# A change to a kernel

A Trainium2 kernel in raw Bass. Each change is traced through the code before it is run; then its result is given, and at the end why.

## The inputs

From the reference program:

~~~python
kernel_name = 'mk_xattn_ffn_d2_seqx_r4_0dbe17'
~~~

The reference program's inputs, by name, type and shape:

~~~text
x: float32 [8, 256, 512]
ctx_2048: float32 [8, 256, 512]
mask_SxS2_bc0: bool [256, 256]
mask_BxS2_bk0: bool [8, 256]
L0_xattn_Wq: float32 [512, 512]
L0_xattn_bq: float32 [512]
L0_xattn_Wk: float32 [128, 512]
L0_xattn_bk: float32 [128]
L0_xattn_Wv: float32 [128, 512]
L0_xattn_bv: float32 [128]
L0_xattn_Wo: float32 [512, 512]
L0_xattn_bo: float32 [512]
L0_ffn_w1: float32 [2048, 512]
L0_ffn_g1: float32 [512]
L0_ffn_w2: float32 [2048, 512]
L0_ffn_g2: float32 [512]
L0_ffn_w3: float32 [512, 2048]
L0_ffn_g3: float32 [2048]
L1_xattn_gamma: float32 []
L1_ffn_w_gate_up: float32 [4096, 512]
L1_ffn_w_down: float32 [512, 2048]
~~~

## The kernel

This version passes the check below. Parts that the changes do not touch are left out, as marked.

~~~python
from contextlib import ExitStack
from itertools import islice
import concourse.bass as bass
from concourse import mybir
ALU = mybir.AluOpType
ACT = mybir.ActivationFunctionType
AX = mybir.AxisListType
F32 = mybir.dt.float32
BF16 = mybir.dt.bfloat16
U8 = mybir.dt.uint8
P = 128
BATCH, SEQ, D = 8, 256, 512
TOKENS = BATCH * SEQ
DC = D // P
ST = SEQ // P
HEADS, GROUPS, HD = 32, 8, 16
SHARE = HEADS // GROUPS
# ... lines 18 to 26 left out
DMA = 16
QJ = 4
# ... lines 29 to 34 left out
def need(engine, semaphore, value):
    if isinstance(value, int) and value <= 0:
        return
    engine.wait_ge(semaphore, value)
# ... lines 39 to 43 left out
    def __init__(self, engine, semaphore, base=0, steps=None):
        self.engine, self.semaphore, self.base, self.steps, self.count = engine, semaphore, base, steps, 0
# ... lines 46 to 49 left out
def build_masked_attention(nc, io, keep, x_in, x_out):
# ... lines 51 to 59 left out
    MAXES = (0, 0, 2, 2, 3, 3, 3, 3)
    with ExitStack() as ctx:
        sb = lambda name, shape, dt: ctx.enter_context(nc.sbuf_tensor(name, shape, dt))
        ones_row = sb("ones_row", [P, P], BF16)
        xz = sb("a_xz", [P, ST, D], F32)
        xr = sb("a_xr", [P, ST, D], F32)
# ... lines 66 to 74 left out
        c_lo = sb("a_ctx_lo", [P, DC, SEQ], BF16)
        k_hi = sb("a_k_hi", [P, SEQ], BF16)
        k_lo = sb("a_k_lo", [P, SEQ], BF16)
# ... lines 78 to 98 stand in the diff
        m2 = sb("a_max_split", [P, 2, MU, QJ], BF16)
        m_t = sb("a_max_t", [2 * MU, QJ * P], BF16)
        tern = sb("a_tern_stage", [P, 2, 3, TU], F32)
        part = sb("a_abs_sums", [P, ROUNDS, 3], F32)
        tot = sb("a_abs_total", [P, 3], F32)
# ... lines 104 to 116 stand in the diff
        stage = keep["w123t"][:].rearrange("p j n -> p (j n)").bitcast(F32)[:, 0:W]
        wcol, at = {}, 0
        for name, n in PARTS:
# ... lines 120 to 122 left out
        def weight(half, name):
# ... lines 124 to 132 left out
        def place(tile, j):
            half = j % (QJ // ST)
            return tile[half * QI:(half + 1) * QI, j // (QJ // ST), :]
        @block.sync
        def _(sp):
            def inputs(n):
                need(sp, s["zt_done"], n)
                for j in range(QJ):
                    sp.dma_start(place(xz, j), rows(x_in, n, j)).then_inc(s["xz_loaded"], DMA)
                need(sp, s["ctx_split"], 2 * n)
                sp.dma_start(cf[:], io["ctx_t"][:, n * SEQ:(n + 1) * SEQ].rearrange("(c p) t -> p c t", p=P))\
                    .then_inc(s["ctx_loaded"], DMA)
# ... lines 145 to 200 left out
            for b in range(BATCH):
# ... lines 202 to 210 left out
                for j in range(QJ):
                    sp.wait_ge(s["x_updated"], ST * b + j // (QJ // ST) + 1)
                    sp.dma_start(rows(x_out, b, j), place(xr, j)).then_inc(s["stored"], DMA)
            sp.wait_ge(s["stored"], BATCH * QJ * DMA)
        @block.gpsimd
        def _(pool):
            g = nc.gpsimd
            g.memset(keep["ident_bf"][:], 0.0).then_inc(s["ident"], 1)
            g.memset(keep["ident"][:], 0.0).then_inc(s["ident"], 1)
            pool.wait_ge(s["ident"], 2)
            for m in (keep["ident_bf"], keep["ident"]):
                g.affine_select(out=m[:], in_=m[:], compare_op=ALU.not_equal, fill=1.0, base=0,
                                pattern=[[-1, P]], channel_multiplier=1).then_inc(s["ident"], 1)
            g.memset(keep["half"][:], -0.5).then_inc(s["ident"], 1)
            pool.wait_ge(s["ident"], 5)
            def inputs(n):
                pool.wait_ge(s["ctx_loaded"], (n + 1) * DMA)
                need(pool, s["kv_proj"], n)
                g.tensor_copy(c_hi[:], cf[:]).then_inc(s["ctx_split"], 1)
                pool.wait_ge(s["ctx_split"], 2 * n + 1)
                g.tensor_tensor(c_lo[:], cf[:], c_hi[:], ALU.subtract).then_inc(s["ctx_split"], 1)
            def scales(n):
                pool.wait_ge(s["stats_done"], 2 * ST * (n + 1))
                need(pool, s["z_ready"], ST * n)
                g.tensor_scalar(ve[:], mv[:, :, 1], LN_EPS, None, ALU.add).then_inc(s["rstd_done"], 1)
                pool.wait_ge(s["rstd_done"], 2 * n + 1)
                g.tensor_tensor(rstd[:], ve[:], keep["half"][:, 0:ST], ALU.pow).then_inc(s["rstd_done"], 1)
                pool.wait_ge(s["rstd_done"], 2 * n + 2)
# ... lines 239 to 257 stand in the diff
            g.memset(keep["round"][:], ROUND).then_inc(s["ident"], 1)
# ... lines 259 to 278 stand in the diff
                name = ORDER[i]
                act.wait_ge(s[name], DMA)
                act.activation(keep["w_hi"][:, cols[name]], stage[:, cols[name]], ACT.Copy).then_inc(s["w_hi"], 1)
            def normalise(n):
                act.wait_ge(s["shift_done"], ST * (n + 1))
                act.wait_ge(s["xz_loaded"], (n + 1) * QJ * DMA)
                need(act, s["zt_done"], n)
                for t in range(ST):
# ... lines 287 to 316 stand in the diff
                    act.wait_ge(s["kv_proj"], n + 1)
                    need(act, s["k_out"], n * 3 * DMA)
                    act.activation(k_hi[:], X[:, 0, 0:SEQ], ACT.Identity, bias=keep["bk"][:]).then_inc(s["k_hi"], 1)
                if b is not None:
                    out_high(b, DC - 1)
                if n == 0:
                    normalise(1)
                if n is not None:
                    need(act, s["q_out"], n * 6 * DMA)
                    for half in range(2):
                        act.wait_ge(s["q_proj"], 2 * n + half + 1)
                        for c in range(2):
                            last = act.activation(q_hi[:, half, :, c, :],
                                                  X[:, 1 - half, c * SEQ:(c + 1) * SEQ].rearrange("p (j i) -> p j i", j=QJ),
                                                  ACT.Identity, bias=keep["bq"][:, 2 * half + c:2 * half + c + 1])
                        last.then_inc(s["q_hi"], 1)
            def load_piece(r):
                if r < 2 * ROUNDS:
                    need(act, s["tern_used"], 3 * (r - 1))
                    column = (r % ROUNDS) * TU
                    act.dma_start(tern[:, r % 2], io["w123"].rearrange("p (j n) -> p j n", j=3)[:, :, column:column + TU])\
                        .then_inc(s["tern_loaded"], DMA)
            def third(r, j):
                act.wait_ge(s["tern_loaded"], (r + 1) * DMA)
# ... lines 341 to 348 left out
            def exponentials(b, e):
                g = e // 2
                need(act, s["pv_done"], GROUPS * b + g - 1)
                for jj in range(2):
                    u = 2 * e + jj
                    act.wait_ge(s["score_units"], 4 * GROUPS * b + u + 1)
                    act.activation(pr[:, e % 4, :, jj * P:(jj + 1) * P].rearrange("p r (a i) -> p a r i", a=2),
                                   B[:, u % 2, :].rearrange("p (a r i) -> p a r i", a=2, r=SHARE), ACT.Exp,
                                   scale=HD ** -0.5).then_inc(s["exp_done"], 1)
# ... lines 358 to 375 stand in the diff
            split_weight(2)
            load_piece(0)
# ... lines 378 to 394 left out
        def _(dve):
            v = nc.vector
            def inputs(n):
                dve.wait_ge(s["xz_loaded"], (n + 1) * QJ * DMA)
                need(dve, s["shift_done"], ST * n)
                need(dve, s["z_ready"], ST * n)
                for t in range(ST):
                    v.bn_stats(bn[:, t, :], xz[:, t, :]).then_inc(s["stats_done"], 1)
                for t in range(ST):
                    dve.wait_ge(s["stats_done"], 2 * ST * n + ST + t)
                    v.bn_aggr(mv[:, t, :], bn[:, t, :]).then_inc(s["stats_done"], 1)
            def split_weight(i):
                name = ORDER[i]
# ... lines 408 to 428 stand in the diff
                    for c in range(2):
                        k = 2 * half + c
                        last = v.scalar_tensor_tensor(out=q_lo[:, half, :, c, :],
                                                      in0=X[:, 1 - half, c * SEQ:(c + 1) * SEQ].rearrange("p (j i) -> p j i", j=QJ),
                                                      scalar=keep["bq"][:, k:k + 1], in1=q_hi[:, half, :, c, :],
                                                      op0=ALU.add, op1=ALU.subtract)
# ... lines 435 to 447 stand in the diff
                    dve.wait_ge(s["k_hi"], n + 1)
# ... lines 449 to 465 stand in the diff
                    constants()
                if n is not None:
                    queries_low(n)
                if b is not None:
                    dve.wait_ge(s["bo_added"], ST * (b + 1))
                    for t in range(ST):
                        dve.wait_ge(s["o_proj"], ST * b + t + 1)
                        v.tensor_tensor(xr[:, t, :], X[:, 2 + t, :], xr[:, t, :], ALU.add).then_inc(s["x_updated"], 1)
            def reduce_unit(n, u):
                dve.wait_ge(s["max_units"], MU * n + u + 1)
                v.tensor_reduce(negm[:, u, :], X[:, 2 * (u % 2):2 * (u % 2) + 2, :].rearrange("p a (j k) -> p (a j) k", k=SEQ),
                                AX.X, ALU.max, negate=True).then_inc(s["max_done"], 1)
            def split_max(n):
                dve.wait_ge(s["max_done"], MU * (n + 1))
                v.tensor_scalar(nanm[:], negm[:], -0.1 * MASKED, 3e38, ALU.is_gt, ALU.mult).then_inc(s["m_fix"], 1)
                dve.wait_ge(s["m_fix"], 2 * n + 1)
                v.scalar_tensor_tensor(out=fixm[:], in0=nanm[:], scalar=10.0, in1=negm[:], op0=ALU.mult,
                                       op1=ALU.add).then_inc(s["m_fix"], 1)
                dve.wait_ge(s["m_fix"], 2 * n + 2)
                need(dve, s["mt_done"], n)
                v.tensor_copy(m2[:, 0], fixm[:]).then_inc(s["m_split"], 1)
                dve.wait_ge(s["m_split"], 2 * n + 1)
                v.tensor_tensor(m2[:, 1], fixm[:], m2[:, 0], ALU.subtract).then_inc(s["m_split"], 1)
# ... lines 489 to 505 stand in the diff
                            v.tensor_scalar(keep["w123t"][:, j, (r - ROUNDS) * TU:(r - ROUNDS + 1) * TU], tern[:, r % 2, j, :],
                                            ROUND, ROUND, ALU.add, ALU.subtract).then_inc(s["tern_used"], 1)
                if more:
                    split_max(b + 1)
                if b == TOTAL_AT:
                    dve.wait_ge(s["tern_used"], 3 * ROUNDS)
                    v.tensor_reduce(tot[:], part[:].rearrange("p r j -> p j r"), AX.X, ALU.add).then_inc(s["total"], 1)
                    dve.wait_ge(s["total"], 2)
                    v.tensor_scalar(sc[:, 0, :], TOT, 1.0 / (D * FF), None, ALU.mult).then_inc(s["total"], 1)
# ... lines 515 to 551 left out
            v.tensor_scalar(pad_bias, pad_u8.rearrange("b (o k) -> b o k", o=1).broadcast_to([BATCH, GROUPS, SEQ]),
                            MASKED, None, ALU.mult).then_inc(s["constants"], 1)
            split_weight(0)
            split_weight(1)
            v.tensor_scalar(mask_b, mask_u8, MASKED, None, ALU.mult).then_inc(s["constants"], 1)
            dve.wait_ge(s["ident"], 3)
            v.tensor_copy(qs[0][0:QI].rearrange("p h (j i) -> p (h j) i", i=QI),
                          keep["ident_bf"][0:QI, 0:QI].rearrange("p (o i) -> p o i", o=1)
                          .broadcast_to([QI, HEADS * QJ, QI])).then_inc(s["constants"], 1)
# ... lines 561 to 572 left out
        def _(pe):
            halves = (("w_hi", 0), ("w_hi", 1), ("w_lo", 0))
            def transpose_max(m):
                pe.wait_ge(s["m_split"], 2 * (m + 1))
                for j in range(QJ):
# ... lines 578 to 593 stand in the diff
                    if m is not None:
                        pe.wait_ge(s["max_done"], MU * (m + 1))
                    for t in range(ST):
                        for c in range(DC):
                            dst = X[:, 2 + c // 2, (c % 2) * SEQ + t * P:(c % 2) * SEQ + (t + 1) * P]
# ... lines 599 to 605 stand in the diff
                    pe.wait_ge(s["total"], 1)
                    pe.matmul(TOT, keep["ones"][:], tot[:], start=True, stop=True).then_inc(s["total"], 1)
                    pe.wait_ge(s["total"], 3)
                if n is not None:
# ... lines 610 to 614 left out
                    for k in range(DC):
                        for i, (h, lo) in enumerate(halves):
                            pe.matmul(X[:, 0, 0:SEQ], w[h, "wk"][:, k, :], (c_lo if lo else c_hi)[:, k, :],
                                      start=(k == 0 and i == 0), stop=(k == DC - 1 and i == 2))
                    for t in range(ST):
                        for k in range(DC):
                            for i, (h, lo) in enumerate(halves):
                                last = pe.matmul(X[:, 0, SEQ + t * P:SEQ + (t + 1) * P],
                                                 (c_lo if lo else c_hi)[:, k, t * P:(t + 1) * P], w[h, "wv"][:, k, :],
# ... lines 624 to 630 stand in the diff
                        pe.wait_ge(s["mt_copied"], m + 1)
                    if n == 0:
                        pe.wait_ge(s["w_lo"], 3)
                    for half in range(2):
                        if half:
                            pe.wait_ge(s["v_ready"], n + 1)
                        for c in range(2):
                            o = (2 * half + c) * P
                            for k in range(DC):
                                for i, (h, lo) in enumerate(halves):
                                    last = pe.matmul(X[:, 1 - half, c * SEQ:(c + 1) * SEQ], w[h, "wq"][:, k, o:o + P],
                                                     (zt_lo if lo else zt_hi)[:, k, :],
                                                     start=(k == 0 and i == 0), stop=(k == DC - 1 and i == 2))
                        last.then_inc(s["q_proj"], 1)
                if b is not None:
                    for t in range(ST):
                        if b + 1 < BATCH:
                            first_scores(b + 1, t)
                        if t == 0:
                            pe.wait_ge(s["o_lo"], DC * (b + 1))
                            if b == 0:
                                pe.wait_ge(s["w_lo"], 4)
                            if n is None:
                                pe.wait_ge(s["x_updated"], ST * b)
# ... lines 655 to 659 left out
                        last.then_inc(s["o_proj"], 1)
            def max_unit(n, u):
                par, grp = n % 2, u // 2
                if u == 0:
                    pe.wait_ge(stacked[par], (n // 2 + 1) * 3 * DMA)
                    need(pe, s["x_updated"], ST * (n - 1))
                    if n == 0:
                        pe.wait_ge(s["constants"], 7)
                        pe.wait_ge(s["q_lo"], 4)
                    if n == 1:
                        pe.wait_ge(s["same1"], 2)
                if u >= 2:
                    pe.wait_ge(s["max_done"], MU * n + u - 1)
                for j in range(QJ):
                    last = pe.matmul(X[:, 2 * (u % 2) + j // 2, (j % 2) * SEQ:(j % 2 + 1) * SEQ],
                                     qflat[par][0:K_MAX, 2 * u * SEQ + j * P:2 * u * SEQ + (j + 1) * P],
                                     ks[par][0:K_MAX, j, grp, :], start=True, stop=True)
                last.then_inc(s["max_units"], 1)
            def score_unit(b, e, jj):
                par, grp, kt, u = b % 2, e // 2, e % 2, 2 * e + jj
                queries = qflat[par][0:K_ALL, SHARE * grp * SEQ:SHARE * (grp + 1) * SEQ]\
                    .rearrange("p (c j n) -> p c j n", c=2, j=QJ)
                need(pe, s["exp_done"], 4 * GROUPS * b + u - 1)
                for a in range(2):
                    j = 2 * jj + a
                    last = pe.matmul(B[:, u % 2, a * SEQ:(a + 1) * SEQ], ks[par][0:K_ALL, j, grp, kt * P:(kt + 1) * P],
# ... lines 686 to 705 stand in the diff
                    pe.wait_ge(s["shift_loaded"], (b + 1) * DMA)
                for jj in range(2):
                    score_unit(b, kt, jj)
            def attend(b):
                for g in range(GROUPS):
                    units = list(range(sum(MAXES[:g]), sum(MAXES[:g + 1]))) if b + 1 < BATCH else []
# ... lines 712 to 723 stand in the diff
                    weigh(b, g)
            pe.wait_ge(s["ident"], 5)
            project(0, None, None)
            project(1, None, None)
            for u in range(MU):
                max_unit(0, u)
# ... lines 730 to 735 left out
def build_ternary_ffn(nc, io, keep, x_in, x_out):
# ... lines 737 to 746 left out
    with ExitStack() as ctx:
        sb = lambda name, shape, dt: ctx.enter_context(nc.sbuf_tensor(name, shape, dt))
# ... lines 749 to 812 left out
        def _(pool):
            g = nc.gpsimd
            def x_chain(p):
# ... lines 816 to 823 left out
                link(2, g.tensor_tensor(cx[:, 1, :], cx[:, 0, :], keep["half"][:, 0:2], ALU.pow))
# ... lines 825 to 828 left out
                link(6, g.tensor_tensor(cx[:, 5, :], cx[:, 4, :], keep["half"][:, 0:2], ALU.pow))
# ... lines 830 to 833 left out
                spread = [cx[:, k, :].rearrange("p (t o) -> p t o", o=1).broadcast_to([P, 2, 2]) for k in (6, 7)]
# ... lines 835 to 853 left out
                link(2, g.tensor_tensor(ch[:, 1:2], ch[:, 0:1], keep["half"][:, 0:1], ALU.pow))
# ... lines 855 to 1088 left out
def build_sequence_attention(nc, io, keep, x_in, x_out):
    QT = D // P
    MQ = 4 * QT
    EG = 2 * QT
    RING = 5
    with ExitStack() as ctx:
        sb = lambda name, shape, dt: ctx.enter_context(nc.sbuf_tensor(name, shape, dt))
# ... lines 1096 to 1111 left out
        pr = sb("c_probs", [P, 2, 4, D], F32)
# ... lines 1113 to 1115 left out
        os_sb = sb("c_out_sums", [P, 2, 2, D], F32)
        r16 = sb("c_sums_recip", [P, 16], F32)
        rb = sb("c_recip_rows", [P, D], F32)
# ... lines 1119 to 1121 left out
        OS = ctx.enter_context(nc.psum_tensor("c_psOS", [P, 2, 2, 512], F32))
# ... lines 1123 to 1214 left out
        def _(pool):
# ... lines 1216 to 1220 left out
            def inputs(n):
                need(pool, s["stats_done"], 2 * ST * (n + 1))
                need(pool, s["z_ready"], ST * n)
                g.tensor_scalar(ve[:], mv[:, :, 1], LN_EPS, None, ALU.add).then_inc(s["ve_done"], 1)
                pool.wait_ge(s["ve_done"], 2 * n + 1)
                g.tensor_tensor(rstd[:], ve[:], keep["half"][:, 0:ST], ALU.pow).then_inc(s["ve_done"], 1)
                pool.wait_ge(s["ve_done"], 2 * n + 2)
                for t in range(ST):
                    g.tensor_scalar(nmr[:, t:t + 1], mv[:, t, 0:1], rstd[:, t:t + 1], -1.0, ALU.mult, ALU.mult)\
                        .then_inc(s["rstd_done"], 1)
                pool.wait_ge(s["rstd_done"], ST * (n + 1))
                pool.wait_ge(s["x_loaded"], (n + 1) * DMA)
                need(pool, s["z_lo"], n)
                for t in range(ST):
                    g.tensor_scalar(z[:, t, :], x[:, n % RING, t, :], rstd[:, t:t + 1], nmr[:, t:t + 1], ALU.mult, ALU.add)\
                        .then_inc(s["z_ready"], 1)
# ... lines 1237 to 1248 left out
            def spread(b, quad):
                k = 2 * b + quad
                pool.wait_ge(s["recip_done"], k + 1)
                need(pool, s["recip_turned"], k)
                g.tensor_copy(rb[:].rearrange("p (n r) -> p n r", r=32),
                              r16[:].rearrange("p (n o) -> p n o", o=1).broadcast_to([P, 16, 32]))\
                    .then_inc(s["recip_spread"], 1)
# ... lines 1256 to 1258 left out
                g.tensor_tensor(row, ret[:], row, ALU.add).then_inc(s["x_updated"], 1)
# ... lines 1260 to 1275 left out
        def _(act):
# ... lines 1277 to 1280 left out
            def inputs(n):
                act.wait_ge(s["z_ready"], ST * (n + 1))
                need(act, s["q_out"], n * 2 * DMA)
                act.activation(z_hi[:], z[:], ACT.Copy).then_inc(s["z_hi"], 1)
# ... lines 1285 to 1297 left out
            def results(b, quad):
                act.wait_ge(s["pv_done"], EG * b + QT * (quad + 1))
                need(act, s["ret_done"], 2 * b + quad - 1)
                act.activation(os_sb[:, quad].rearrange("p a n -> p (a n)"), OS[:, quad].rearrange("p a n -> p (a n)"),
                               ACT.Copy).then_inc(s["os_copied"], 1)
# ... lines 1303 to 1328 left out
        def _(dve):
            v = nc.vector
            def inputs(n):
                dve.wait_ge(s["x_loaded"], (n + 1) * DMA)
                need(dve, s["rstd_done"], ST * n)
                for t in range(ST):
                    v.bn_stats(bn[:, t, :], x[:, n % RING, t, :]).then_inc(s["stats_done"], 1)
                for t in range(ST):
                    need(dve, s["stats_done"], ST * 2 * n + ST + t)
                    v.bn_aggr(mv[:, t, :], bn[:, t, :]).then_inc(s["stats_done"], 1)
# ... lines 1339 to 1346 left out
                v.tensor_copy(m2[:, 0, :], negm[:]).then_inc(s["m_split"], 1)
                dve.wait_ge(s["m_split"], 2 * (2 * n + quad) + 1)
                v.tensor_tensor(m2[:, 1, :], negm[:], m2[:, 0, :], ALU.subtract).then_inc(s["m_split"], 1)
            def reciprocals(b, quad):
                k = 2 * b + quad
                dve.wait_ge(s["sums_turned"], k + 1)
                need(dve, s["recip_spread"], k)
                v.reciprocal(r16[:].rearrange("p (a j) -> p a j", a=QT),
                             OS[:, quad, 1, :].rearrange("p (a j r) -> p a j r", a=QT, j=4)[:, :, :, 0])\
                    .then_inc(s["recip_done"], 1)
# ... lines 1357 to 1390 left out
        def _(pe):
# ... lines 1392 to 1404 left out
            def score(b, par, e, j):
# ... lines 1406 to 1408 left out
                head, kt = 4 * (e // QT) + j, e % QT
                pe.matmul(B[:, j % 2, :], ks[par][0:K1 + 2, head, kt * P:(kt + 1) * P], qs[par][0:K1 + 2, head, :],
                          start=True, stop=True).then_inc(s["score_units"], 1)
            def outputs(b, par, e):
                kt = e % QT
# ... lines 1414 to 1420 left out
            def sums(b, e):
                kt = e % QT
# ... lines 1423 to 1428 left out
            def turn_sums(b, quad):
                pe.wait_ge(s["os_copied"], 2 * b + quad + 1)
                for a in range(QT):
                    last = pe.transpose(OS[:, quad, 1, a * P:(a + 1) * P], os_sb[:, quad, 1, a * P:(a + 1) * P], keep["ident"][:])
                last.then_inc(s["sums_turned"], 1)
            def turn_recips(b, quad):
                pe.wait_ge(s["recip_spread"], 2 * b + quad + 1)
                for a in range(QT):
                    last = pe.transpose(OS[:, quad, 1, a * P:(a + 1) * P], rb[:, a * P:(a + 1) * P], keep["ident"][:])
                last.then_inc(s["recip_turned"], 1)
# ... lines 1439 to 1448 left out
            def attend(b, par, n, m):
                pe.wait_ge(s["v_loaded"], (b + 1) * DMA)
                for e in range(EG):
# ... lines 1452 to 1457 left out
                    units = range(max(4 * i - 1, 0), MQ if i == 3 else 4 * i + 3) if n is not None else ()
                    following = (b, par, e + 1) if e + 1 < EG else (n, 1 - par, 0)
                    units = iter(units)
# ... lines 1461 to 1476 left out
def build_gated_ffn(nc, io, keep, x_in, out):
    CT = 4
# ... lines 1479 to 1481 left out
    with ExitStack() as ctx:
        sb = lambda name, shape, dt: ctx.enter_context(nc.sbuf_tensor(name, shape, dt))
        xz = sb("d_xz", [P, CT, D], F32)
        z = sb("d_z", [P, CT, D], F32)
        xr = sb("d_xr", [P, CT, D], F32)
# ... lines 1487 to 1549 left out
                g.tensor_tensor(rstd[:], ve[:], keep["half"][:, 0:CT], ALU.pow).then_inc(s["rstd_done"], 1)
# ... lines 1551 to 1565 left out
            def transpose(c):
                for k in range(DC):
                    act.wait_ge(s["zt_done"], DC * c + k + 1)
                    act.activation(zt[0][:, k, :], GU[:, k, :], ACT.Copy).then_inc(s["zt_hi"], 1)
# ... lines 1570 to 1610 left out
            def transpose(c):
                for k in range(DC):
                    dve.wait_ge(s["zt_hi"], DC * c + k + 1)
                    v.tensor_tensor(zt[1][:, k, :], GU[:, k, :], zt[0][:, k, :], ALU.subtract).then_inc(s["zt_lo"], 1)
# ... lines 1615 to 1634 left out
                    v.tensor_tensor(xr[:, t, :], DN[:, t, :], xr[:, t, :], ALU.add).then_inc(s["x_updated"], 1)
# ... lines 1636 to 1638 left out
            def transpose(c):
                pe.wait_ge(s["z_ready"], CT * (c + 1))
                need(pe, s["silu_done"], FC * c)
                need(pe, s["h_done"], FC * c)
                for k in range(DC):
                    for t in range(CT):
                        last = pe.transpose(GU[:, k, t * P:(t + 1) * P], z[:, t, k * P:(k + 1) * P], keep["ident"][:])
                    last.then_inc(s["zt_done"], 1)
# ... lines 1647 to 1674 left out
        sb = lambda name, shape, dt: ctx.enter_context(nc.sbuf_tensor(name, shape, dt))
        keep = {
            "ident": sb("ident", [P, P], F32), "ident_bf": sb("ident_bf", [P, P], BF16),
            "ones": sb("ones", [P, P], F32), "half": sb("minus_half", [P, 4], F32),
            "round": sb("round_bias", [P, 1], F32),
            "inv_mean": sb("inv_mean", [P, 3], F32), "level": sb("level", [P, 3], F32),
        }
# ... lines 1682 to 1696 left out
def kernel(**inputs):
    import numpy as np
    import concourse.bacc as bacc
    from concourse.bass_utils import run_bass_kernel_spmd
    def t(a):
        return np.ascontiguousarray(np.asarray(a).T)
    def chunks(a):
# ... lines 1704 to 1711 stand in the diff
        "ctx": np.ascontiguousarray(np.asarray(inputs["ctx_2048"]).reshape(TOKENS, D)),
        "ctx_t": t(np.asarray(inputs["ctx_2048"]).reshape(TOKENS, D)),
# ... lines 1714 to 1720 stand in the diff
        "w_last": np.concatenate([gate_up, chunks(inputs["L1_ffn_w_down"])], axis=1),
        "w123": np.concatenate([chunks(inputs[f"L0_ffn_w{i}"]) for i in (1, 2, 3)], axis=1),
# ... lines 1723 to 1726 left out
    for name, shape, dt in (("pad_rows", (BATCH, GROUPS * SEQ), BF16), ("k_scr", (3, HD, GROUPS, SEQ), BF16),
# ... lines 1728 to 1736 left out
~~~

## The check

Each version is built for the chip and then run in the instruction-level simulator with its race detector on. The run must end, and the outputs must be finite and agree with the reference within bounds. A version can fail by a data race, a semaphore race, a deadlock, NaN or inf, wrong values, a read of memory that it has not written, or a refusal by the build. The simulator fills memory that was never written with NaN and refuses most reads of bytes that still belong to an earlier tile.

## Change 1, to the kernel above

~~~diff
--- before.py
+++ after.py
@@ -78,21 +78,19 @@
         q_hi = sb("a_q_hi", [P, DC // 2, QJ, 2, QI], BF16)
         q_lo = sb("a_q_lo", [P, DC // 2, QJ, 2, QI], BF16)
         v1 = [sb(f"a_v{i}", [P, ST, GROUPS, 2 * HD], F32) for i in range(2)]
-        one = sb("a_one", [P, 2, 2 * HD], F32)
         qs = [sb(f"a_qs{i}", [P, HEADS, SEQ], BF16) for i in range(2)]
         ks = [sb(f"a_ks{i}", [P, QJ, GROUPS, SEQ], BF16) for i in range(2)]
         pr = sb("a_probs", [P, 4, SHARE, SEQ], F32)
         os_sb = sb("a_out_sums", [P, 2, SEQ], F32)
-        r16 = sb("a_sums_recip", [P, ST, GROUPS], F32)
-        rb = sb("a_recip_rows", [P, ST, P], F32)
-        o_t = sb("a_out_t", [P, DC, SEQ], F32)
+        rq = sb("a_sums_recip", [P, ST, SHARE], F32)
+        o_q = sb("a_out_q", [P, 2, ST, P], F32)
         o_hi = sb("a_out_hi", [P, DC, SEQ], BF16)
         o_lo = sb("a_out_lo", [P, DC, SEQ], BF16)
         spare = pr[:].rearrange("p a r t -> p (a r t)")
         mask_u8 = spare[0:QI, 0:SEQ].bitcast(U8).rearrange("p (j k) -> p j k", j=QJ)
         mask_b = spare[0:QI, SEQ:3 * SEQ].bitcast(BF16).rearrange("p (j k) -> p j k", j=QJ)
         pad_u8 = spare[0:BATCH, 3 * SEQ:3 * SEQ + SEQ // 4].bitcast(U8)
-        pad_bias = o_t[0:BATCH].rearrange("p c t -> p (c t)").bitcast(BF16).rearrange("p (g k) -> p g k", g=GROUPS)
+        pad_bias = spare[0:BATCH, 4 * SEQ:8 * SEQ].bitcast(BF16).rearrange("p (g k) -> p g k", g=GROUPS)
         negm = sb("a_negmax", [P, MU, QJ], F32)
         nanm = sb("a_nanmax", [P, MU, QJ], F32)
         fixm = sb("a_fixmax", [P, MU, QJ], F32)
@@ -104,13 +102,16 @@
         sc = sb("a_scalars", [P, 24, 3], F32)
         X = ctx.enter_context(nc.psum_tensor("a_psX", [P, 4, 512], F32))
         B = ctx.enter_context(nc.psum_tensor("a_psB", [P, 2, 512], F32))
-        OS = ctx.enter_context(nc.psum_tensor("a_psOS", [P, 2, 2, SEQ], F32))
+        OS = ctx.enter_context(nc.psum_tensor("a_psOS", [P, 512], F32))
+        TB = ctx.enter_context(nc.psum_tensor("a_psTB", [P, 2, SEQ], F32))
+        TURNED, BACK = TB[:, 0, :], TB[:, 1, :]
+        by_query = TURNED.rearrange("p (t r d) -> p t r d", t=ST, r=SHARE)
         TOT = X[:, 0, 0:3]
         names = ("wq wk wv wo c_loaded masks_in pad_out ident constants same1 w_hi w_lo "
                  "xz_loaded ctx_loaded xr_loaded stats_done rstd_done shift_done z_ready ctx_split kv_proj "
                  "k_hi k_lo v_ready zt_done zt_hi zt_lo q_proj q_hi q_lo k_out q_out stacked0 stacked1 max_units max_done "
-                 "m_fix m_split mt_done mt_copied mt_out shift_loaded score_units exp_done pv_done os_copied sums_turned "
-                 "recip_done recip_spread recip_turned o_norm o_hi o_lo o_proj x_updated bo_added stored tern_loaded "
+                 "m_fix m_split mt_done mt_copied mt_out shift_loaded score_units exp_done pv_done os_copied turned "
+                 "recip_done o_norm turned_back o_hi o_lo o_proj x_updated bo_added stored tern_loaded "
                  "tern_used tanh_done total scalar_chain").split()
         s = {n: ctx.enter_context(nc.semaphore("a_" + n)) for n in names}
         stacked = [s["stacked0"], s["stacked1"]]
@@ -239,19 +240,10 @@
                 for t in range(ST):
                     g.tensor_scalar(nmr[:, t:t + 1], mv[:, t, 0:1], rstd[:, t:t + 1], -1.0, ALU.mult, ALU.mult)\
                         .then_inc(s["shift_done"], 1)
-            def spread(b, c):
-                k = DC * b + c
-                pool.wait_ge(s["recip_done"], k + 1)
-                need(pool, s["recip_turned"], k)
-                g.tensor_copy(rb[:].rearrange("p t (n d) -> p (t n) d", d=HD),
-                              r16[:].rearrange("p t (n o) -> p (t n) o", o=1).broadcast_to([P, ST * GROUPS, HD]))\
-                    .then_inc(s["recip_spread"], 1)
             scales(0)
             inputs(0)
             for i in range(2):
-                g.memset(v1[i][:], 0.0).then_inc(s["ident"], 1)
-                g.memset(one[:, i, i * HD:(i + 1) * HD], 1.0).then_inc(s["ident"], 1)
-                g.memset(one[:, i, (1 - i) * HD:(2 - i) * HD], 0.0).then_inc(s["ident"], 1)
+                g.memset(v1[i][:], 1.0).then_inc(s["ident"], 1)
             scales(1)
             inputs(1)
             g.memset(keep["ones"][:], 1.0).then_inc(s["ident"], 1)
@@ -259,20 +251,16 @@
             pool.wait_ge(s["constants"], 7)
             g.tensor_copy(ks[1][0:QI], ks[0][0:QI]).then_inc(s["same1"], 1)
             g.tensor_copy(qs[1][0:QI], qs[0][0:QI]).then_inc(s["same1"], 1)
-            pool.wait_ge(s["ident"], 13)
+            pool.wait_ge(s["ident"], 9)
             pool.wait_ge(s["same1"], 2)
             for b in range(BATCH):
-                for c in range(DC):
-                    spread(b, c)
-                    if c == 0 and b + 2 < BATCH:
-                        scales(b + 2)
-                    if c == 1 and b + 2 < BATCH:
-                        inputs(b + 2)
-                    if c == 2:
-                        pool.wait_ge(s["c_loaded"], 5 * DMA)
-                        pool.wait_ge(s["xr_loaded"], (b + 1) * QJ * DMA)
-                        for t in range(ST):
-                            g.tensor_tensor(xr[:, t, :], xr[:, t, :], keep["bo"][:], ALU.add).then_inc(s["bo_added"], 1)
+                if b + 2 < BATCH:
+                    scales(b + 2)
+                    inputs(b + 2)
+                pool.wait_ge(s["c_loaded"], 5 * DMA)
+                pool.wait_ge(s["xr_loaded"], (b + 1) * QJ * DMA)
+                for t in range(ST):
+                    g.tensor_tensor(xr[:, t, :], xr[:, t, :], keep["bo"][:], ALU.add).then_inc(s["bo_added"], 1)
         @block.scalar
         def _(act):
             def split_weight(i):
@@ -287,30 +275,28 @@
                     act.activation(xz[:, t, :], xz[:, t, :], ACT.Identity, scale=rstd[:, t:t + 1], bias=nmr[:, t:t + 1])\
                         .then_inc(s["z_ready"], 1)
             def out_high(b, c):
-                act.wait_ge(s["o_norm"], DC * b + c + 1)
+                act.wait_ge(s["turned_back"], DC * b + c + 1)
                 if c == 0:
                     need(act, s["o_proj"], ST * b)
-                act.activation(o_hi[:, c, :], o_t[:, c, :], ACT.Copy).then_inc(s["o_hi"], 1)
-            def results(b, c):
-                act.wait_ge(s["pv_done"], GROUPS * b + 2 * c + 2)
-                need(act, s["o_norm"], DC * b + c)
-                act.activation(os_sb[:].rearrange("p a t -> p (a t)"), OS[:, c % 2].rearrange("p a t -> p (a t)"), ACT.Copy)\
-                    .then_inc(s["os_copied"], 1)
+                act.activation(o_hi[:, c, :], BACK, ACT.Copy).then_inc(s["o_hi"], 1)
+            def results(b, g):
+                k = GROUPS * b + g
+                act.wait_ge(s["pv_done"], k + 1)
+                need(act, s["turned"], k - 1)
+                act.activation(os_sb[:, g % 2, :], OS[:, 0:SEQ], ACT.Copy).then_inc(s["os_copied"], 1)
             def copy_max(m):
                 act.wait_ge(s["mt_done"], m + 1)
                 need(act, s["mt_out"], m * DMA)
                 act.activation(m_t[:], X[0:2 * MU, 1, :].bitcast(BF16)[:, 0:QJ * P], ACT.Copy).then_inc(s["mt_copied"], 1)
             def project(n, m, b):
                 if b is not None:
-                    results(b, DC - 1)
+                    results(b, GROUPS - 1)
                 if n is not None:
                     act.wait_ge(s["zt_done"], n + 1)
                     act.activation(zt_hi[:], X[:, 2:4, :].rearrange("p a (c t) -> p (a c) t", t=SEQ), ACT.Copy)\
                         .then_inc(s["zt_hi"], 1)
                 if m is not None:
                     copy_max(m)
-                if b is not None:
-                    out_high(b, DC - 2)
                 if n is not None:
                     if n == 0:
                         act.wait_ge(s["c_loaded"], 5 * DMA)
@@ -358,18 +344,17 @@
             def attend(b):
                 for g in range(1, GROUPS):
                     behind = thirds(b, g)
-                    if g in (3, 5, 7):
-                        results(b, (g - 3) // 2)
                     exponentials(b, 2 * g)
                     for k in behind[:1]:
                         third(*k)
                     exponentials(b, 2 * g + 1)
+                    results(b, g - 1)
+                    if g in (3, 5, 7):
+                        out_high(b, (g - 3) // 2)
                     for k in behind[1:]:
                         third(*k)
                     if g == 6 and b + 2 < BATCH:
                         normalise(b + 2)
-                    if g in (5, 7):
-                        out_high(b, (g - 5) // 2)
             split_weight(0)
             split_weight(1)
             normalise(0)
@@ -408,21 +393,22 @@
                 dve.wait_ge(s["w_hi"], i + 1)
                 v.tensor_tensor(keep["w_lo"][:, cols[name]], stage[:, cols[name]], keep["w_hi"][:, cols[name]],
                                 ALU.subtract).then_inc(s["w_lo"], 1)
-            def reciprocals(b, c):
-                k = DC * b + c
-                dve.wait_ge(s["sums_turned"], k + 1)
-                need(dve, s["recip_spread"], k)
-                v.reciprocal(r16[:], OS[:, c % 2, 1, :].rearrange("p (t n d) -> p t n d", t=ST, n=GROUPS)[:, :, :, 0])\
-                    .then_inc(s["recip_done"], 1)
-            def normalise(b, c):
-                need(dve, s["o_lo"], DC * (b - 1) + c + 1)
-                dve.wait_ge(s["recip_turned"], DC * b + c + 1)
-                v.tensor_tensor(o_t[:, c, :], OS[:, c % 2, 1, :], os_sb[:, 0, :], ALU.mult).then_inc(s["o_norm"], 1)
+            def normalise(b, g):
+                k, c = GROUPS * b + g, g // 2
+                dve.wait_ge(s["turned"], k + 1)
+                v.reciprocal(rq[:], by_query[:, :, :, HD]).then_inc(s["recip_done"], 1)
+                if g % 2 == 0:
+                    need(dve, s["turned_back"], DC * b + c - 1)
+                dve.wait_ge(s["recip_done"], k + 1)
+                v.tensor_tensor(o_q[:, c % 2, :, (g % 2) * P // 2:(g % 2 + 1) * P // 2].rearrange("p t (r d) -> p t r d", d=HD),
+                                by_query[:, :, :, 0:HD],
+                                rq[:].rearrange("p t (r o) -> p t r o", o=1).broadcast_to([P, ST, SHARE, HD]),
+                                ALU.mult).then_inc(s["o_norm"], 1)
             def out_low(b, c):
                 dve.wait_ge(s["o_hi"], DC * b + c + 1)
                 if c == 0:
                     need(dve, s["o_proj"], ST * b)
-                v.tensor_tensor(o_lo[:, c, :], o_t[:, c, :], o_hi[:, c, :], ALU.subtract).then_inc(s["o_lo"], 1)
+                v.tensor_tensor(o_lo[:, c, :], BACK, o_hi[:, c, :], ALU.subtract).then_inc(s["o_lo"], 1)
             def queries_low(n):
                 for half in range(2):
                     dve.wait_ge(s["q_hi"], 2 * n + half + 1)
@@ -435,13 +421,11 @@
                     last.then_inc(s["q_lo"], 1)
             def project(n, b):
                 if b is not None:
-                    reciprocals(b, DC - 1)
+                    normalise(b, GROUPS - 1)
                 if n is not None:
                     dve.wait_ge(s["zt_hi"], n + 1)
                     v.tensor_tensor(zt_lo[:], X[:, 2:4, :].rearrange("p a (c t) -> p (a c) t", t=SEQ), zt_hi[:],
                                     ALU.subtract).then_inc(s["zt_lo"], 1)
-                if b is not None:
-                    out_low(b, DC - 2)
                 if n == 0:
                     split_weight(2)
                 if n is not None:
@@ -449,17 +433,12 @@
                     v.scalar_tensor_tensor(out=k_lo[:], in0=X[:, 0, 0:SEQ], scalar=keep["bk"][:], in1=k_hi[:],
                                            op0=ALU.add, op1=ALU.subtract).then_inc(s["k_lo"], 1)
                     if n < 2:
-                        dve.wait_ge(s["ident"], 11)
+                        dve.wait_ge(s["ident"], 7)
                         dve.wait_ge(s["c_loaded"], 5 * DMA)
-                    for odd in range(2):
-                        for t in range(ST):
-                            last = v.tensor_tensor(
-                                v1[n % 2][:, t, odd::2, odd * HD:(odd + 1) * HD],
-                                X[:, 0, SEQ + t * P:SEQ + (t + 1) * P].rearrange("p (g d) -> p g d", d=HD)[:, odd::2],
-                                keep["bv"][:, t].rearrange("p (g d) -> p g d", d=HD)[:, odd::2], ALU.add)
-                    last.then_inc(s["v_ready"], 1)
+                    v.tensor_tensor(v1[n % 2][:, :, :, 0:HD],
+                                    X[:, 0, SEQ:2 * SEQ].rearrange("p (t g d) -> p t g d", t=ST, d=HD),
+                                    keep["bv"][:].rearrange("p t (g d) -> p t g d", d=HD), ALU.add).then_inc(s["v_ready"], 1)
                 if b is not None:
-                    normalise(b, DC - 1)
                     out_low(b, DC - 1)
                 if n == 0:
                     inputs(1)
@@ -489,17 +468,17 @@
             def attend(b):
                 more = b + 1 < BATCH
                 for g in range(GROUPS):
-                    if more:
-                        for u in range(sum(MAXES[:g]), sum(MAXES[:g + 1])):
-                            reduce_unit(b + 1, u)
-                    if g in (2, 4, 6):
-                        reciprocals(b, g // 2 - 1)
+                    units = list(range(sum(MAXES[:g]), sum(MAXES[:g + 1]))) if more else []
+                    for u in units[:1]:
+                        reduce_unit(b + 1, u)
                     if g in (3, 5, 7):
-                        normalise(b, (g - 3) // 2)
+                        out_low(b, (g - 3) // 2)
+                    for u in units[1:]:
+                        reduce_unit(b + 1, u)
+                    if g >= 1:
+                        normalise(b, g - 1)
                     if g == 3 and b + 2 < BATCH:
                         inputs(b + 2)
-                    if g in (5, 7):
-                        out_low(b, (g - 5) // 2)
                     for r, j in thirds(b, g):
                         if r >= ROUNDS:
                             dve.wait_ge(s["tanh_done"], 3 * (r - ROUNDS) + j + 1)
@@ -578,16 +557,19 @@
                     last = pe.transpose(X[0:2 * MU, 1, :].bitcast(BF16)[:, j * P:(j + 1) * P],
                                         m2[:].rearrange("p a u j -> p (a u) j")[:, :, j], keep["ident_bf"][:])
                 last.then_inc(s["mt_done"], 1)
-            def turn_sums(b, c):
-                pe.wait_ge(s["os_copied"], DC * b + c + 1)
+            def turn(b, g):
+                k = GROUPS * b + g
+                pe.wait_ge(s["os_copied"], k + 1)
+                need(pe, s["o_norm"], k)
+                need(pe, s["o_lo"], DC * b + min(g // 2, DC - 1))
                 for t in range(ST):
-                    last = pe.transpose(OS[:, c % 2, 1, t * P:(t + 1) * P], os_sb[:, 1, t * P:(t + 1) * P], keep["ident"][:])
-                last.then_inc(s["sums_turned"], 1)
-            def turn_recips(b, c):
-                pe.wait_ge(s["recip_spread"], DC * b + c + 1)
+                    last = pe.transpose(TURNED[:, t * P:(t + 1) * P], os_sb[:, g % 2, t * P:(t + 1) * P], keep["ident"][:])
+                last.then_inc(s["turned"], 1)
+            def turn_back(b, c):
+                pe.wait_ge(s["o_norm"], GROUPS * b + 2 * c + 2)
                 for t in range(ST):
-                    last = pe.transpose(OS[:, c % 2, 1, t * P:(t + 1) * P], rb[:, t, :], keep["ident"][:])
-                last.then_inc(s["recip_turned"], 1)
+                    last = pe.transpose(BACK[:, t * P:(t + 1) * P], o_q[:, c % 2, t, :], keep["ident"][:])
+                last.then_inc(s["turned_back"], 1)
             def project(n, m, b):
                 if n is not None:
                     pe.wait_ge(s["z_ready"], ST * (n + 1))
@@ -599,7 +581,7 @@
                             last = pe.transpose(dst, xz[:, t, c * P:(c + 1) * P], keep["ident"][:])
                     last.then_inc(s["zt_done"], 1)
                 if b is not None:
-                    turn_sums(b, DC - 1)
+                    turn(b, GROUPS - 1)
                 if m is not None:
                     transpose_max(m)
                 if b == TOTAL_AT:
@@ -624,7 +606,7 @@
                                                  start=(k == 0 and i == 0), stop=(k == DC - 1 and i == 2))
                     last.then_inc(s["kv_proj"], 1)
                 if b is not None:
-                    turn_recips(b, DC - 1)
+                    turn_back(b, DC - 1)
                 if n is not None:
                     pe.wait_ge(s["zt_lo"], n + 1)
                     if m is not None:
@@ -686,20 +668,13 @@
                                      queries[:, :, j, :], start=True, stop=True)
                 last.then_inc(s["score_units"], 1)
             def weigh(b, grp):
-                par, c = b % 2, grp // 2
-                if grp % 2 == 0:
-                    need(pe, s["o_norm"], DC * b + c - 1)
-                pe.wait_ge(s["exp_done"], 4 * (GROUPS * b + grp + 1))
+                par, k = b % 2, GROUPS * b + grp
+                need(pe, s["os_copied"], k)
+                pe.wait_ge(s["exp_done"], 4 * (k + 1))
                 for kt in range(2):
                     for r in range(SHARE):
-                        pe.matmul(OS[32 * r:32 * r + 32, c % 2, 0, :], v1[par][:, kt, grp, :],
-                                  pr[:, (2 * grp + kt) % 4, r, :], start=(grp % 2 == 0 and kt == 0),
-                                  stop=(grp % 2 == 1 and kt == 1), skip_group_check=True)
-                for kt in range(2):
-                    for r in range(SHARE):
-                        last = pe.matmul(OS[32 * r:32 * r + 32, c % 2, 1, :], one[:, grp % 2, :],
-                                         pr[:, (2 * grp + kt) % 4, r, :], start=False,
-                                         stop=(grp % 2 == 1 and kt == 1), skip_group_check=True)
+                        last = pe.matmul(OS[32 * r:32 * r + 32, 0:SEQ], v1[par][:, kt, grp, :],
+                                         pr[:, (2 * grp + kt) % 4, r, :], start=(kt == 0), stop=(kt == 1))
                 last.then_inc(s["pv_done"], 1)
             def first_scores(b, kt):
                 if kt == 0:
@@ -712,12 +687,14 @@
                     if g + 1 < GROUPS:
                         score_unit(b, 2 * g + 2, 0)
                         score_unit(b, 2 * g + 2, 1)
-                    for u in units:
+                    for u in units[:1]:
                         max_unit(b + 1, u)
-                    if g in (2, 4, 6):
-                        turn_sums(b, g // 2 - 1)
                     if g in (3, 5, 7):
-                        turn_recips(b, (g - 3) // 2)
+                        turn_back(b, (g - 3) // 2)
+                    for u in units[1:]:
+                        max_unit(b + 1, u)
+                    if g >= 1:
+                        turn(b, g - 1)
                     if g + 1 < GROUPS:
                         score_unit(b, 2 * g + 3, 0)
                         score_unit(b, 2 * g + 3, 1)
@@ -1704,8 +1681,6 @@
         a = np.asarray(a).T
         return np.ascontiguousarray(a.reshape(-1, P, a.shape[1]).transpose(1, 0, 2)).reshape(P, -1)
     by_share = np.arange(D).reshape(GROUPS, SHARE, HD).transpose(1, 0, 2).reshape(-1)
-    wo = t(inputs["L0_xattn_Wo"]).reshape(GROUPS // 2, 2, SHARE, HD, D).transpose(0, 2, 1, 3, 4)
-    wo = np.ascontiguousarray(wo).reshape(D, D)
     gate_up = chunks(inputs["L1_ffn_w_gate_up"]).reshape(P, DC, 2, FC, P).transpose(0, 3, 2, 1, 4).reshape(P, -1)
     arrays = {
         "x": np.ascontiguousarray(np.asarray(inputs["x"]).reshape(TOKENS, D)),
@@ -1714,7 +1689,7 @@
         "mask_qk": np.ascontiguousarray(np.asarray(inputs["mask_SxS2_bc0"])),
         "mask_pad": np.ascontiguousarray(np.asarray(inputs["mask_BxS2_bk0"])),
         "wq": np.ascontiguousarray(t(inputs["L0_xattn_Wq"])[:, by_share]), "wk": t(inputs["L0_xattn_Wk"]), "wv": t(inputs["L0_xattn_Wv"]),
-        "wo": wo, "bq": t(np.asarray(inputs["L0_xattn_bq"])[by_share].reshape(DC, P)), "bk": np.asarray(inputs["L0_xattn_bk"]),
+        "wo": t(inputs["L0_xattn_Wo"]), "bq": t(np.asarray(inputs["L0_xattn_bq"])[by_share].reshape(DC, P)), "bk": np.asarray(inputs["L0_xattn_bk"]),
         "bv": np.asarray(inputs["L0_xattn_bv"]), "bo": np.asarray(inputs["L0_xattn_bo"]),
         "g1": np.asarray(inputs["L0_ffn_g1"]), "g2": np.asarray(inputs["L0_ffn_g2"]), "g3": np.asarray(inputs["L0_ffn_g3"]),
         "gamma": np.asarray(inputs["L1_xattn_gamma"]).reshape(1),
~~~

### Trace

**1. Hunks in order.**
- Buffers: `one`, `r16`, `rb`, `o_t` go. `rq` [P,2,4] and `o_q` [P,2,2,P] come. `pad_bias` moves from `o_t` into `spare`, that is `pr`.
- PSUM: OS becomes [P,512], and TB [P,2,SEQ] holds TURNED and BACK.
- Semaphores: `turned` and `turned_back` replace three others.
- Pool: `spread` goes; `v1` is set to 1.0; the ident wait becomes 9 (DVE's becomes 7); the loop becomes scales, inputs, bo add.
- ACT: `results` runs per group; `out_high` reads BACK.
- DVE: `normalise` runs per group on TURNED; one v1 write; `out_low` reads BACK.
- PE: `turn`, `turn_back`; `weigh` uses V and ones in one 32-column weight and drops `skip_group_check`.
- Host: `wo` loses its permutation.

**2. Space and the moved `pad_bias`.** PSUM: X 4 banks, B 2, OS 1 (512×4 = 2048 bytes), TB 1 (2×256×4 = 2048), 8 in all. SBUF shrinks. In `spare`, mask_u8 has words 0–255, mask_b 256–767, pad_u8 768–831 and pad_bias 1024–2047, which is 2048 bf16 = 8×256. No overlap. Could `exponentials(0, 1)` overwrite slot 1 of `pr` while the pad DMA still reads it? The exp waits on `score_units`, and those scores read the stacked operands that must carry the pad rows. The pad DMA and its waits are left out; the printed lines show no shorter route to the exp.

**3. Ident.** Pool counts 2 + 2 + 1 = 5, the two `v1` memsets give 7, ones and round give 9. `dve.wait_ge(s["ident"], 7)` covers both v1 tiles, since the ones memset is issued only after scales(1) and inputs(1). With `spread` gone, what orders PE's read of `keep["ones"]`? The pool passes ident 9 before scales(2); that raises `shift_done`, ACT's normalise(2) waits for it and raises `z_ready`, and PE's project(2) waits for that. The TOT matmul stands after this wait in a project with b set. Ordered. The values of TOTAL_AT and the body of `third` are left out.

**4. Pool without `spread`.** scales(n) waits stats_done 4(n+1) and z_ready 2n, so rstd and nmr are free. inputs(n) waits kv_proj n, so c_hi and c_lo are free. The bo add waits xr_loaded. None relied on the removed pacing, and their relative order is the former one.

**5. `weigh` on OS.** `need(pe, s["os_copied"], k)` means results of k-1 have been read. Each r writes partitions 32r..32r+31 with start at kt=0 and accumulates at kt=1. Does r=1's start clear r=0's bits? PSUM's zero region, by the Trainium skill's PSUM page, is the bank times the quadrants written; each r has its own quadrant, so no. All four groups are open together, and the check is no longer skipped. The old form had groups sharing a quadrant and a half with no start; the new groups share none. How the group check delimits a group is not printed; by quadrant it closes.

**6. v1 contents.** Columns 0:16 are V and 16:32 stay 1.0. The write is one [P,2,8,16] operand from X[:,0,256:512], viewed (t g d) = 2×8×16, three free dims, with bv in SBUF: one PSUM input. For reuse at n, k_hi n+1 follows kv_proj n+1, which PE issues after weigh(n-2), and matmuls complete in order. Safe.

**7. TB bank, the riskiest place.** PE writes either half; DVE reads both; ACT reads BACK. The PSUM page makes any two engines on one bank and quadrant a collision, so halves do not help.
- Attend g=3: `turn_back(b,0)` waits o_norm 8b+2. Turns 0 and 1 are the only ones issued, so DVE is off the bank. ACT then reads BACK; `out_low` waits `o_hi`; `turn(b,2)` waits o_lo 4b+1.
- g=4: turn 3 waits 4b+1. g=5: turn_back 1 waits o_norm 4, turn 4 waits o_lo +2. g=7: turn_back 2, then turn 6 waits +3.
- Project: turn 7 uses min(3,3)=3, before turn_back 3, which waits o_norm 8b+8. Then turn(b+1,0) waits o_lo 4(b+1).
- Each turn waits o_norm k, so the earlier TURNED read is done. DVE cannot read TURNED while ACT reads BACK, because the next turn needs o_lo, which follows o_hi. No collision.

**8. SBUF reuse.** `os_sb[g%2]` at k waits turned k-1, so turn k-2 has read it. `o_q[c%2]` at even g waits turned_back 4b+c-1, so chunk c-2 has been turned back. Can the reciprocal overwrite `rq` under the previous multiply? It waits turned k+1, and that turn waited o_norm k, raised by that multiply. The multiply waits its own recip_done k+1, so the DVE read-after-write is covered. o_hi and o_lo still wait o_proj at c=0.

**9. Deadlock, attend.**
- g=1: PE turn(0) needs results(0), in ACT's g=1 after exps 2 and 3, whose scores precede it; pv_done 1 is there.
- g=3: PE scores e=8 need ACT's exps 6 and 7, ahead of out_high. max 2 waits reduce 0. turn_back 0 needs DVE normalise(1), in DVE's g=2. ACT results(2), out_high(0), DVE out_low(0), then turn(2). DVE reduces unit 2, then out_low, then unit 3, matching PE.
- g=5: units 7,8,9; max 9 waits max_done 8, so reduce 7, done before out_low. 
- g=7: max 15 waits reduce 13, again the first unit of that trip.
- Could a third block ACT? The first, before results, can need only DVE thirds of earlier trips; the later ones follow results and out_high, on which normalise(g-1) depends. The inner waits of `third` are left out. Scores 2g+3 need the next ACT trip's exps, whose pv_done demand is g, already issued.

**10. Deadlock, project.** ACT's results(7) comes first. PE turn(7) needs o_norm 8b+7 and o_lo 4b+3, both from DVE's g=7. At TOTAL_AT, DVE blocks on total 2 before normalise(7); PE reaches TOT after turn(7) and transpose_max, neither needing normalise(7) (split_max precedes). Then DVE normalise(7), PE turn_back(3) after kv_proj, ACT k_hi then out_high(3), DVE out_low(3) after v_ready. PE's waits for zt_lo and v_ready find those earlier in DVE order. The final b uses the same path with n absent.

**11. Values and operands.** TURNED is [query, t, r, 32]: column HD is the sum, 0:HD the numerator. `rq` broadcasts over d; out, in0 and in1 are [P,2,4,16], with one PSUM input. The slice is 0:64 or 64:128. Feature = 128c + 64(g%2) + 16r + d = 64g + 16r + d, the unpermuted row of Wo; the old permutation had parity inside r. BACK is [feature, t·128+query], matching o_hi[:, c, :]. All 128 rows of os_sb are written, so the transposes take in no unwritten bytes. The fp32 transposes match PSUM's dtype.

**12. Weighing.** No fault was found. The riskiest new access is the TURNED/BACK bank; it is closed by `need(pe, s["o_lo"], DC * b + min(g // 2, DC - 1))` with the o_norm waits. Residual risk lies in the dropped group-check flag and the unseen pad DMA waits. A pass is forecast.

Verdict before the run: it passes the check (chance of passing: 86 in 100).

### Result

The version passed the check. It also gave the right result on a Trainium2 chip.

## Why change 1 passed

A near version failed with a data race:

~~~text
PsumBankConflict: PSUM bank conflict (core 0): DVE READ(a_psOS) and the earlier PE WRITE(a_psOS) both use PSUM bank 6, partitions 0-31, and nothing orders them: the earlier instruction is PE instruction #315 and engine DVE is only synchronized with PE instructions through #306.
Prior Instruction I-3332 :  PE Matmult out=[dt.float32@a_psOS_set:[[1024, 32], [1, 256]]] in=[dt.float32@a_probs_set+1024:[[4096, 128], [1, 256]], dt.float32@a_v0_set+320:[[512, 128], [1, 32]]] start_tensor_calc=False stop_tensor_calc=True tile_size=(128, 32) tile_position=(0, 0) 
[cut]
~~~

From that version to this one (the hunks that bear on the fault; 11 others are left out):

~~~diff
--- before.py
+++ after.py
@@ -103,6 +103,7 @@
         X = ctx.enter_context(nc.psum_tensor("a_psX", [P, 4, 512], F32))
         B = ctx.enter_context(nc.psum_tensor("a_psB", [P, 2, 512], F32))
-        OS = ctx.enter_context(nc.psum_tensor("a_psOS", [P, 2, 2, SEQ], F32))
-        TURNED, BACK = OS[:, 0, 1, :], OS[:, 1, 1, :]
+        OS = ctx.enter_context(nc.psum_tensor("a_psOS", [P, 512], F32))
+        TB = ctx.enter_context(nc.psum_tensor("a_psTB", [P, 2, SEQ], F32))
+        TURNED, BACK = TB[:, 0, :], TB[:, 1, :]
         by_query = TURNED.rearrange("p (t r d) -> p t r d", t=ST, r=SHARE)
         TOT = X[:, 0, 0:3]
@@ -283,5 +284,5 @@
                 act.wait_ge(s["pv_done"], k + 1)
                 need(act, s["turned"], k - 1)
-                act.activation(os_sb[:, g % 2, :], OS[:, g % 2, 0, :], ACT.Copy).then_inc(s["os_copied"], 1)
+                act.activation(os_sb[:, g % 2, :], OS[:, 0:SEQ], ACT.Copy).then_inc(s["os_copied"], 1)
             def copy_max(m):
                 act.wait_ge(s["mt_done"], m + 1)
@@ -480,13 +469,15 @@
                 more = b + 1 < BATCH
                 for g in range(GROUPS):
-                    if more:
-                        for u in range(sum(MAXES[:g]), sum(MAXES[:g + 1])):
-                            reduce_unit(b + 1, u)
-                    if g >= 2:
-                        normalise(b, g - 2)
+                    units = list(range(sum(MAXES[:g]), sum(MAXES[:g + 1]))) if more else []
+                    for u in units[:1]:
+                        reduce_unit(b + 1, u)
+                    if g in (3, 5, 7):
+                        out_low(b, (g - 3) // 2)
+                    for u in units[1:]:
+                        reduce_unit(b + 1, u)
+                    if g >= 1:
+                        normalise(b, g - 1)
                     if g == 3 and b + 2 < BATCH:
                         inputs(b + 2)
-                    if g in (5, 7):
-                        out_low(b, (g - 5) // 2)
                     for r, j in thirds(b, g):
                         if r >= ROUNDS:
@@ -571,4 +562,5 @@
                 pe.wait_ge(s["os_copied"], k + 1)
                 need(pe, s["o_norm"], k)
+                need(pe, s["o_lo"], DC * b + min(g // 2, DC - 1))
                 for t in range(ST):
                     last = pe.transpose(TURNED[:, t * P:(t + 1) * P], os_sb[:, g % 2, t * P:(t + 1) * P], keep["ident"][:])
@@ -576,5 +568,4 @@
             def turn_back(b, c):
                 pe.wait_ge(s["o_norm"], GROUPS * b + 2 * c + 2)
-                need(pe, s["o_lo"], DC * b + c)
                 for t in range(ST):
                     last = pe.transpose(BACK[:, t * P:(t + 1) * P], o_q[:, c % 2, t, :], keep["ident"][:])
@@ -684,9 +670,9 @@
             def weigh(b, grp):
                 par, k = b % 2, GROUPS * b + grp
-                need(pe, s["os_copied"], k - 1)
+                need(pe, s["os_copied"], k)
                 pe.wait_ge(s["exp_done"], 4 * (k + 1))
                 for kt in range(2):
                     for r in range(SHARE):
-                        last = pe.matmul(OS[32 * r:32 * r + 32, grp % 2, 0, :], v1[par][:, kt, grp, :],
+                        last = pe.matmul(OS[32 * r:32 * r + 32, 0:SEQ], v1[par][:, kt, grp, :],
                                          pr[:, (2 * grp + kt) % 4, r, :], start=(kt == 0), stop=(kt == 1))
                 last.then_inc(s["pv_done"], 1)
@@ -702,10 +688,12 @@
                         score_unit(b, 2 * g + 2, 0)
                         score_unit(b, 2 * g + 2, 1)
-                    for u in units:
+                    for u in units[:1]:
                         max_unit(b + 1, u)
-                    if g >= 2:
-                        turn(b, g - 2)
-                    if g in (4, 6):
-                        turn_back(b, g // 2 - 2)
+                    if g in (3, 5, 7):
+                        turn_back(b, (g - 3) // 2)
+                    for u in units[1:]:
+                        max_unit(b + 1, u)
+                    if g >= 1:
+                        turn(b, g - 1)
                     if g + 1 < GROUPS:
                         score_unit(b, 2 * g + 3, 0)
~~~

TB is the fragile place. `TURNED` and `BACK` share one bank, which PE writes, DVE reads in both halves and ACT reads in `BACK`. The Trainium skill's PSUM page counts a collision by bank and quadrant, whatever the columns. `turn` therefore waits for `o_norm` k and for `need(pe, s["o_lo"], DC * b + min(g // 2, DC - 1))`. `turn_back` waits for `o_norm` 8b+2c+2, so both earlier TURNED reads are over. `out_low` waits for `o_hi`.

The near version had `TURNED` at `OS[:, 0, 1, :]`, in the same bank as the even groups' accumulator `OS[32 * r:32 * r + 32, grp % 2, 0, :]`. The PE instruction named writes 256 columns at the start of `a_psOS` from `a_v0_set+320`. As 320 = 256 + 64, that is kt 1, group 2, r 0: `weigh(0, 2)`. Its only gates were `os_copied` k-1 and `exp_done`, never `o_norm`. The DVE read is that of `normalise(b, 0)`, released by `turn(b, g - 2)` in the same trip. DVE is synchronized through #306, the last transpose of that turn. The four matmuls of `score_unit(b, 2 * g + 3, 0)` and `score_unit(b, 2 * g + 3, 1)` are #307 to #310, the four of kt 0 are #311 to #314, and #315 is kt 1, r 0.

In the passing version `weigh` writes only OS, which ACT alone reads, gated by `need(pe, s["os_copied"], k)`. No DVE read of that bank remains. The bank rule is both the message's and the PSUM page's.

The trace in hindsight. The forecast was right. Step 7 decided it, with step 5 for OS: it treated the two halves of TB as one bank and ran the turns and turn_backs 0 to 3 against `o_norm` and `o_lo`. It does not name turn 5, which waits for `o_lo` 4b+2. Recounted: turn 3 waits for 4b+1, turn 4 for 4b+2, turn 6 and turn 7 for 4b+3; max 9 waits for reduce 7, max 15 for reduce 13. Step 2 (pad DMA waits) and steps 3 and 9 (inside of `third`, value of TOTAL_AT) rested on left-out lines. The run settles those for the simulator, and settles that the group check accepts `weigh` without `skip_group_check`. Step 7 could have added that an accumulator beside TURNED would be unsafe without a wait for the DVE read of that bank.

To carry over. When transposes or accumulators are moved within PSUM, list for each 2 KiB bank every engine that touches any column of it, and check that each PE write waits for the last read of the whole bank, not only of its own columns.
